# A change to a kernel

A Trainium2 kernel in Tile for eight cores. Each change is traced through the code before it is run; then its result is given, and at the end why.

## The inputs

From the reference program:

~~~python
kernel_name = 'mk_vit_tower_cls_d1_tok_img1024_r4_d35e48'
~~~

The reference program's inputs, by name, type and shape, before any split over the cores:

~~~text
x: bfloat16 [4, 512, 256, 4]
cls_tok: bfloat16 [1, 1, 256]
L0_tok_W0: bfloat16 [512, 256]
L0_tok_W1: bfloat16 [512, 256]
L0_tok_Wo: bfloat16 [256, 512]
L0_attn_Wq1: bfloat16 [256, 256]
L0_attn_Wq2: bfloat16 [256, 256]
L0_attn_Wk1: bfloat16 [256, 256]
L0_attn_Wk2: bfloat16 [256, 256]
L0_attn_Wv: bfloat16 [256, 512]
L0_attn_Wc: bfloat16 [512, 256]
L0_attn_lq1: bfloat16 [16, 16]
L0_attn_lk1: bfloat16 [16, 16]
L0_attn_lq2: bfloat16 [16, 16]
L0_attn_lk2: bfloat16 [16, 16]
L0_ffn_router_w: bfloat16 [64, 256]
L0_ffn_correction_bias: bfloat16 [64]
L0_ffn_up_w: bfloat16 [64, 256, 128]
L0_ffn_down_w: bfloat16 [64, 128, 256]
L0_ffn_shared_up_w: bfloat16 [256, 512]
L0_ffn_shared_down_w: bfloat16 [512, 256]
~~~

## The kernel

This version passes the check below. Parts that the changes do not touch are left out, as marked.

~~~python
import contextlib
import math
import ml_dtypes
import numpy as np
import concourse.bass as bass
import concourse.tile as tile
from concourse import mybir
BF = mybir.dt.bfloat16
F32 = mybir.dt.float32
ALU = mybir.AluOpType
ACTF = mybir.ActivationFunctionType
AX = mybir.AxisListType
LAMBDA_INIT = 0.8 - 0.6 * math.exp(-0.3 * (2 - 1))
LN_EPS = 1e-5
NEG = -1.0e30
BIGMASK = 3.0e38
SAFE = 40.0
BSCALE = 33.0
def input_shard_spec():
    return {"x": (("core_a", "core_b"), None, None, None)}
def _consts():
    ident = np.eye(128, dtype=np.float32)
# ... lines 23 to 36 left out
    mm = np.zeros((2, 128, 64), np.float32)
# ... lines 38 to 58 left out
def kernel(tc, ins, outs):
    nc = tc.nc
    PE, ACT, DVE, POOL, SP = nc.tensor, nc.scalar, nc.vector, nc.gpsimd, nc.sync
    out = outs[0]
    mm = PE.matmul
# ... lines 64 to 69 left out
    with contextlib.ExitStack() as es:
        wp = es.enter_context(tc.sbuf_pool(name="wp", bufs=1))
        ps = es.enter_context(tc.psum_pool(name="ps", bufs=1))
        dr = es.enter_context(tc.tile_pool(name="dr", bufs=1, space=bass.MemoryType.DRAM))
        def PS(dtype=F32):
            return ps.tile([128, 2, 512 if dtype == F32 else 1024], dtype, tag="s", bufs=2, name="pss")
        def P1(shape, dtype=F32, tag="p", name="psx"):
            return ps.tile(shape, dtype, tag=tag, bufs=2 if tag == "p" else 1, name=name + tag)
        def W(shape, dtype, name, tag=None):
            return wp.tile(shape, dtype, name=name, tag=tag or name, bufs=1)
        stt = W([128, st_np.shape[1]], BF, "stt")
        ptt = W([128, pt_np.shape[2]], BF, "ptt")
        rows = W([128, 129], F32, "rows")
        x_sb = W([128, 4, 1024], BF, "x_sb", "t8")
        xv = ins["x"][0].rearrange("(n two) d e -> two n (d e)", two=2)
        wall = W([128, 3, 1024], BF, "wall", "w8")
        w0 = wall[:, 0, :].rearrange("p (t d) -> p t d", t=4)
        w1 = wall[:, 1, :].rearrange("p (t d) -> p t d", t=4)
        wo = wall[:, 2, :].rearrange("p (t e) -> p t e", t=2)
        def xload(eng, H, o):
            p_ = par if o == 0 else 1 - par
            eng.dma_start(
                out=x_sb[:, 2 * H + o, :],
                in_=xv[bass.ds(p_, 1), 128 * H : 128 * H + 128, :].rearrange("o n f -> (o n) f"),
            )
# ... lines 95 to 125 left out
        SP.dma_start(out=cbias[:], in_=ins["L0_ffn_correction_bias"].rearrange("(o f) -> o f", o=1).broadcast_to([128, 64]))
        su = W([128, 2, 512], BF, "su")
        SP.dma_start(out=su[:], in_=ins["L0_ffn_shared_up_w"].rearrange("(p t) e -> p t e", t=2))
        sd = W([128, 4, 256], BF, "sd")
        SP.dma_start(out=sd[:], in_=ins["L0_ffn_shared_down_w"].rearrange("(t p) e -> p t e", p=128))
        wu = W([128, 64, 256], BF, "wu")
        wd = W([128, 64, 256], BF, "wd")
        uv = ins["L0_ffn_up_w"].rearrange("e (p t) i -> p e (t i)", t=2)
        dv = ins["L0_ffn_down_w"].rearrange("e i d -> i e d")
        for dst, v in ((wu, uv), (wd, dv)):
            for g in range(4):
                s = slice(16 * g, 16 * g + 16)
# ... lines 138 to 149 left out
        for _ in range(10):
            mm(out=pz[:], lhsT=wz[:, 0:128], rhs=wz[:], start=True, stop=True)
        wqp = W([128, 2, 8, 4, 32], BF, "wqp")
        wkp = W([128, 2, 8, 4, 32], BF, "wkp")
# ... lines 154 to 160 left out
        LI = 1.0 - LAMBDA_INIT
# ... lines 162 to 175 left out
        for a, pre in enumerate(("Wq", "Wk")):
            pgr = P1([128, 4, 128])
            for s_ in range(2):
                for hf in range(2):
                    for kt in range(2):
                        w_ = wn[pre + str(s_ + 1)][:, kt, 128 * hf : 128 * hf + 128]
                        mm(out=pgr[:, 2 * s_ + hf, :], lhsT=w_, rhs=w_, start=kt == 0, stop=kt == 1)
            for i in range(4):
                r_ = slice(32 * i, 32 * i + 32)
                DVE.tensor_reduce(out=grs[r_, a, :], in_=pgr[r_, :, r_], axis=AX.X, op=ALU.add, apply_absolute_value=True)
        grm = W([128, 2], BF, "grm")
        DVE.tensor_reduce(out=grm[:], in_=grs[:], axis=AX.X, op=ALU.max)
        pf = P1([1, 2, 128], BF, tag="m")
        for a in range(2):
            PE.transpose(out=pf[:, a, :], in_=grm[:, a : a + 1], identity=ident)
        fl = W([1, 2], F32, "fl")
        DVE.tensor_reduce(out=fl[:], in_=pf[:], axis=AX.X, op=ALU.max)
        fbb = W([1, 1], BF, "fbb")
        DVE.tensor_tensor(out=fbb[:], in0=fl[:, 0:1], in1=fl[:, 1:2], op=ALU.add)
        fli = W([1, 1], mybir.dt.int32, "fli")
        DVE.tensor_scalar(out=fli[:], in0=fbb[:], scalar1=SAFE / BSCALE, scalar2=None, op0=ALU.is_gt)
        pnb = P1([128, 1], tag="m")
        mm(out=pnb[:], lhsT=augr, rhs=fbb[:], start=True, stop=True)
        nb = W([128, 1], F32, "nb")
        DVE.tensor_copy(out=nb[:], in_=pnb[:])
        negm = W([128, 8, 256], BF, "negm")
        POOL.tensor_copy(out=negm[:].rearrange("p t c -> p (t c)"), in_=nb[:].broadcast_to([128, 2048]))
        wallt = W([128, 3, 2, 512], BF, "wallt")
        w0t, w1t, xt = (wallt[:, i] for i in range(3))
        wot = W([128, 4, 256], BF, "wot")
        def ecopy(eng, o, i):
            if eng is ACT:
                ACT.copy(out=o, in_=i)
            else:
                DVE.tensor_copy(out=o, in_=i)
        xs = x_sb[:].rearrange("p j (d e) -> p j d e", e=4)
        pwt = PS(BF)[:].rearrange("p a (k t f) -> p a k t f", k=2, t=4)
        for a, wsrc in enumerate((w0, w1)):
            for kt in range(2):
                for t in range(4):
                    PE.transpose(out=pwt[:, a, kt, t, :], in_=wsrc[:, t, kt * 128 : kt * 128 + 128], identity=ident)
        for a in range(2):
            ACT.copy(out=wallt[:, a], in_=pwt[:, a].rearrange("p k t f -> p k (t f)"))
        def at(H, n, k=0):
            return slice(n * H + k, n * H + k + n) if isinstance(H, int) else bass.ds(n * H + k, n)
        def xtr(H):
            pt = P1([128, 2, 2, 128], BF)
            for o in range(2):
                for kt in range(2):
                    PE.transpose(out=pt[:, kt, o, :], in_=xs[:, slice(2 * H + o, 2 * H + o + 1) if isinstance(H, int) else bass.ds(2 * H + o, 1), kt * 128 : kt * 128 + 128, 0].rearrange("p o c -> p (o c)"), identity=ident)
            DVE.tensor_copy(out=xt[:, :, at(H, 256)], in_=pt[:].rearrange("p k j f -> p k (j f)"))
        hid = W([128, 4, 512], BF, "hid")
        grelu = W([128, 4, 512], BF, "grelu")
        def mlp(H):
            c = at(H, 256)
            for e2 in range(2):
                es_ = slice(2 * e2, 2 * e2 + 2)
                pgu = PS()[:].rearrange("p a (e c) -> p a e c", e=2)
                pg, pu = pgu[:, 0], pgu[:, 1]
                for w_, p_ in ((w0t, pg), (w1t, pu)):
                    for u in range(2):
                        et = 2 * e2 + u
                        for kt in range(2):
                            i_ = mm(out=p_[:, u, :], lhsT=w_[:, kt, et * 128 : et * 128 + 128], rhs=xt[:, kt, c], start=kt == 0, stop=kt == 1)
                            if u == 0 and kt == 0 and isinstance(H, int):
                                tc.keep_in_program_order(i_)
                ACT.activation(out=grelu[:, es_, c], in_=pg, func=ACTF.Relu)
                DVE.tensor_tensor(out=hid[:, es_, c], in0=pu, in1=grelu[:, es_, c], op=ALU.mult)
        def wotr():
            pt = P1([128, 4, 2, 128], BF)
            for et in range(4):
                for dt in range(2):
                    PE.transpose(out=pt[:, et, dt, :], in_=wo[:, dt, et * 128 : et * 128 + 128], identity=ident)
            for k, eng in enumerate((ACT, DVE)):
                ecopy(eng, wot[:, 2 * k : 2 * k + 2], pt[:, 2 * k : 2 * k + 2].rearrange("p e d f -> p e (d f)"))
        def rstd_from_var(dst, var, n, scale=1.0, bias=None):
            ACT.activation(out=dst, in_=var, func=ACTF.Ln, scale=scale, bias=(bias if bias is not None else eps_t)[0:n, :])
            ACT.activation(out=dst, in_=dst, func=ACTF.Exp, scale=-0.5)
        mhalf = W([128, 4], F32, "mhalf")
        POOL.memset(mhalf[:], -0.5)
        def rstd_pool(dst, var, n, eps):
            POOL.tensor_scalar(out=dst, in0=var, scalar1=eps, scalar2=None, op0=ALU.add)
            w_ = dst.shape[1]
            POOL.tensor_tensor(out=dst, in0=dst, in1=mhalf[0:n, 0:w_] if len(dst.shape) == 2 else mhalf[0:n, 0:w_].unsqueeze(2), op=ALU.pow)
        hnt = W([128, 2, 512], BF, "hnt")
        def lnh_a(H, x_=""):
            st = []
            for o in range(2):
                bn = W([128, 6], F32, f"bn{x_ or H}{o}")
                mv = W([128, 2], F32, f"mv{x_ or H}{o}")
                ph = P1([128, 256])
                for et in range(4):
                    hc = slice(256 * H + 128 * o, 256 * H + 128 * o + 128) if isinstance(H, int) else bass.ds(256 * H + 128 * o, 128)
                    mm(out=ph[:], lhsT=hid[:, et, hc], rhs=wot[:, et, :], start=et == 0, stop=et == 3)
                DVE.bn_stats(out=bn[:], in_=ph[:])
                DVE.bn_aggr(out=mv[:], in_=bn[:])
                st.append((ph, mv))
            return st
        def lnh_r(H, st, x_=""):
            hn = wp.tile([128, 2, 256], BF, tag="hn", bufs=2, name="hnx")
            rss = [W([128, 1], F32, f"rs{x_ or H}{o}") for o in range(2)]
            nb_ = W([128, 1], F32, f"nbb{x_ or H}")
            for o in range(2):
                rstd_from_var(rss[o][:], st[o][1][:, 1:2], 128)
            (ph0, mv0), (ph1, mv1) = st
            DVE.tensor_scalar(out=hn[:, 0, :], in0=ph0[:], scalar1=mv0[:, 0:1], scalar2=rss[0][:], op0=ALU.subtract, op1=ALU.mult)
            DVE.scalar_tensor_tensor(out=nb_[:], in0=mv1[:, 0:1], scalar=-1.0, in1=rss[1][:], op0=ALU.mult, op1=ALU.mult)
            ACT.activation(out=hn[:, 1, :], in_=ph1[:], func=ACTF.Identity, scale=rss[1][:], bias=nb_[:])
            return hn
        def lnh_b(H, hn):
            ho = hnt[:, :, at(H, 256)].rearrange("p k (a o i) -> p k o a i", o=2, i=64)
            for o in range(2):
                pt = P1([128, 2, 128], BF)
                for kt in range(2):
                    PE.transpose(out=pt[:, kt, :], in_=hn[:, o, kt * 128 : kt * 128 + 128], identity=ident)
                ecopy((DVE, ACT)[o], ho[:, :, o], pt[:].rearrange("p k (a i) -> p k a i", i=64))
        def lnh(H, x_=""):
            lnh_b(H, lnh_r(H, lnh_a(H, x_), x_))
        q2 = W([128, 8, 256], BF, "q2")
        hnt_own = hnt[:].rearrange("p k (j c) -> p k j c", c=128)[:, :, :, 0:64]
        def qproj(H, t4s=(0, 1)):
            for t4 in t4s:
                pq = P1([128, 4, 128])
                for u in range(4):
                    for kt in range(2):
                        mm(
                            out=pq[:, u, :].rearrange("p (j c) -> p j c", c=64),
                            lhsT=wqp[:, kt, 4 * t4 + u, :, :].rearrange("p a b -> p (a b)"),
                            rhs=hnt_own[:, kt, 2 * H : 2 * H + 2, :],
                            start=kt == 0,
                            stop=kt == 1,
                        )
                ts_ = slice(4 * t4, 4 * t4 + 4)
                o = q2[:, ts_, 128 * H : 128 * H + 128]
                DVE.scalar_tensor_tensor(out=o, in0=pq, scalar=0.25, in1=negm[:, ts_, 128 * H : 128 * H + 128], op0=ALU.mult, op1=ALU.add)
        def kproj(H, *t2s):
            for t2 in t2s:
                pk = P1([128, 2, 256])
                for u in range(2):
                    for kt in range(2):
                        mm(
                            out=pk[:, u, :],
                            lhsT=wkp[:, kt, 2 * t2 + u, :, :].rearrange("p a b -> p (a b)"),
                            rhs=hnt[:, kt, 256 * H : 256 * H + 256],
                            start=kt == 0,
                            stop=kt == 1,
                        )
                o = kt_sb[:, 2 * t2 : 2 * t2 + 2, 256 * H : 256 * H + 256]
                if t2 % 2 == 0:
                    ACT.activation(out=o, in_=pk[:], func=ACTF.Identity, bias=rows[:, 0:1])
                else:
                    DVE.tensor_scalar(out=o, in0=pk[:], scalar1=rows[:, 0:1], scalar2=None, op0=ALU.add)
        bnc = W([1, 6], F32, "bnc")
        mvc = W([1, 2], F32, "mvc")
# ... lines 330 to 332 left out
        bdk = W([128, 8, 32], BF, "bdk")
        def clskey():
            tc.keep_in_program_order(DVE.bn_stats(out=bnc[:], in_=cls[:]))
            DVE.bn_aggr(out=mvc[:], in_=bnc[:])
            rstd_from_var(rsc[:], mvc[:, 1:2], 1)
            DVE.tensor_scalar(out=hnc[:], in0=cls[:], scalar1=mvc[:, 0:1], scalar2=rsc[:], op0=ALU.subtract, op1=ALU.mult)
        def clskey_b(x_=""):
            pt = P1([128, 2, 2], BF, tag="m")
            for kt in range(2):
                PE.transpose(out=pt[:, kt, 0:1], in_=hnc[:, kt * 128 : kt * 128 + 128], identity=ident[0:1, 0:1])
            DVE.tensor_copy(out=hnct[:], in_=pt[:, :, 0])
            pkc = P1([128, 8], tag="m")
            for t in range(8):
                for kt in range(2):
                    mm(out=pkc[:, t : t + 1], lhsT=wkp[:, kt, t, :, :].rearrange("p a b -> p (a b)"), rhs=hnct[:, kt : kt + 1], start=kt == 0, stop=kt == 1)
            kcs = W([128, 8], F32, "kcs" + x_)
            DVE.tensor_scalar(out=kcs[:], in0=pkc[:], scalar1=rows[:, 0:1], scalar2=None, op0=ALU.add)
            DVE.tensor_tensor(
                out=bdk[:],
                in0=kcs[:].unsqueeze(2).broadcast_to([128, 8, 32]),
                in1=bdm.rearrange("p (t c) -> p t c", c=32),
                op=ALU.mult,
            )
        xtr(0)
        pz2 = PS()[:, 0]
        for _ in range(3):
            tc.keep_in_program_order(mm(out=pz2, lhsT=wz[:, 0:128], rhs=wz[:], start=True, stop=True))
        unsafe = nc.values_load(fli[0:1, 0:1], min_val=0, max_val=1)
        with tc.If(unsafe > 0):
            wotr()
            with tc.For_i(0, 2) as Hr:
                xtr(Hr)
                mlp(Hr)
                lnh(Hr, "f")
            clskey()
            clskey_b("f")
            mx = W([128, 2, 32], F32, "mx")
            maug = W([128, 2, 8, 4, 32], BF, "maug", "kt8")
            POOL.memset(maug[:], 0.0)
            scs = W([128, 2, 32], F32, "scs")
            with tc.For_i(0, 8) as t:
# ... lines 374 to 382 left out
                kf = W([128, 512], BF, "kf", "xf")
                DVE.tensor_scalar(out=qf[:], in0=pq[:], scalar1=0.25, scalar2=None, op0=ALU.mult)
                ACT.copy(out=kf[:], in_=pk[:])
                for H in range(2):
                    psc = P1([128, 4], tag="m")
                    mm(out=psc[:], lhsT=qf[:, H * 128 : H * 128 + 128], rhs=bdk[:, bass.ds(t, 1), bass.ds(4 * t, 4)].rearrange("p o c -> p (o c)"), start=True, stop=True)
                    DVE.tensor_copy(out=scs[:, H, bass.ds(4 * t, 4)], in_=psc[:])
                    nk = 256 * (H + 1)
                    for i in range(4):
                        p1 = P1([128, nk])
                        r_ = slice(32 * i, 32 * i + 32)
                        mm(out=p1[:], lhsT=qf[r_, H * 128 : H * 128 + 128], rhs=kf[r_, 0:nk], start=True, stop=False)
                        mm(out=p1[:, nk - 256 : nk], lhsT=ident, rhs=mask1, start=False, stop=True)
                        DVE.tensor_reduce(out=mx[:, H, bass.ds(4 * t + i, 1)], in_=p1[:], axis=AX.X, op=ALU.max)
            for H in range(2):
                DVE.tensor_tensor(out=mx[:, H, :], in0=mx[:, H, :], in1=scs[:, H, :], op=ALU.max)
                DVE.tensor_scalar(
                    out=maug[:, H, :, :, 16:17], in0=mx[:, H, :].rearrange("p (t i o) -> p t i o", i=4, o=1), scalar1=-1.0, scalar2=None, op0=ALU.mult
                )
            for t in range(8):
# ... lines 403 to 406 left out
        kt_sb = W([128, 8, 512], BF, "kt_sb", "kt8")
        mlp(0)
        wotr()
        xtr(1)
        rwt = W([128, 2, 64], BF, "rwt")
        def rwtr():
            ptw = P1([128, 2, 64], BF, tag="m")
            for kt in range(2):
                PE.transpose(out=ptw[:, kt, :], in_=rw[:, kt::2], identity=ident[0:64, 0:64])
            DVE.tensor_copy(out=rwt[:], in_=ptw[:])
        def psum_pool(dst, src, w, name):
            while w > 1:
                w //= 2
                o = dst if w == 1 else W([128, 2, 16, w], F32, f"{name}{w}", {16: "yt", 8: "h2"}.get(w, f"hs{w}"))[:]
                tc.keep_in_program_order(POOL.tensor_tensor(out=o, in0=src[:, :, :, 0:w], in1=src[:, :, :, w : 2 * w], op=ALU.add))
                src = o
        wv = W([128, 2, 512], BF, "wv")
        wvm = W([128, 2, 16], F32, "wvm")
        def vproj(H):
            pv = PS()
            for k in range(2):
                j = 2 * H + k
                for kt in range(2):
                    mm(out=pv[:, k, :], lhsT=hnt[:, kt, j * 128 : j * 128 + 128], rhs=wv[:, kt, :], start=kt == 0, stop=kt == 1)
            ACT.copy(out=va[:, 2 * H : 2 * H + 2, :, 0:32], in_=pv[:].rearrange("p k (h c) -> p k h c", c=32))
        lp = W([128, 2, 256], F32, "lp")
        ls = W([128, 2, 16], F32, "ls")
        le = W([128, 2, 16], F32, "le")
        nlam = W([128, 16], F32, "nlam")
        def lam():
            tc.keep_in_program_order(ACT.activation(out=le[:], in_=ls[:], func=ACTF.Exp))
            DVE.scalar_tensor_tensor(out=nlam[:], in0=le[:, 1, :], scalar=-LAMBDA_INIT, in1=le[:, 0, :], op0=ALU.add, op1=ALU.subtract)
        def clsval():
            pvc = P1([32, 512], tag="m")
            for kt in range(2):
                mm(out=pvc[:], lhsT=hnct[:, kt : kt + 1].broadcast_to([128, 32]), rhs=wv[:, kt, :], start=kt == 0, stop=kt == 1)
            vcs = W([32, 512], F32, "vcs", "wvn")
            ACT.copy(out=vcs[:], in_=pvc[:])
            for s in range(2):
                e_s = eye32.rearrange("p (h s) -> p h s", s=2)[:, :, s : s + 1]
                POOL.tensor_tensor(
                    out=bdv[0:32, :, s, 0:32],
                    in0=vcs[:].rearrange("p (h c) -> p h c", c=32),
                    in1=e_s.broadcast_to([32, 16, 32]),
                    op=ALU.mult,
                )
                POOL.tensor_copy(out=bdv[0:32, :, s, 32:33], in_=e_s)
        pT1s = [W([128, 2, 4, 512], BF, f"pTb{i}", tg) for i, tg in enumerate(("t8", "w8"))]
        for i in range(2):
            DVE.memset(pT1s[i][:, :, :, 0:64], 0.0)
# ... lines 457 to 459 left out
        pa = P1([128, 2, 256], tag="a")
        def clsscores(H):
            psc = P1([32, 128], tag="m")
            for t in range(8):
                mm(out=psc[:], lhsT=bdk[:, t, :], rhs=q2[:, t, 128 * H : 128 * H + 128], start=t == 0, stop=t == 7)
            ACT.activation(out=pct[0:32, 128 * H : 128 * H + 128], in_=psc[:], func=ACTF.Exp)
        def resid(H):
            for et in range(4):
                mm(
                    out=pa[:, H, :], lhsT=hid[:, et, H * 256 : H * 256 + 128], rhs=wot[:, et, :], start=(H == 0 and et == 0), stop=False, skip_group_check=True
                )
        def HT(n):
            H, tt = divmod(n, 4)
            return H, tt, (pT0s if H == 0 else pT1s)[tt % 2], 2 * H + 1
        def unit(n, k):
            H, tt, pT, nb_ = HT(n)
            nc_ = 64 + 128 * nb_
            s_ = PS()
            pr = k % 2
            us = (0, 1) if H == 0 else (k // 2,)
            off = 0
            for u in us:
                t = 2 * tt + u
                for j in (nb_,) + tuple(range(nb_)):
                    w_ = 64 if j == nb_ else 128
                    for e in range(2):
                        r_ = slice(32 * (2 * pr + e), 32 * (2 * pr + e) + 32)
                        mm(
                            out=s_[:, e, off : off + w_],
                            lhsT=kt_sb[r_, t, 128 * j : 128 * j + 128],
                            rhs=q2[r_, t, 128 * H + 128 - w_ : 128 * H + 128],
                            start=True,
                            stop=True,
                        )
                    off += w_
            if H == 0:
                ACT.activation(out=pT[:, 2 * pr : 2 * pr + 2, :, 64:256], in_=s_[:, :, 0 : 2 * nc_].rearrange("p s (t c) -> p s t c", t=2), func=ACTF.Exp)
            else:
                ACT.activation(out=pT[:, us[0], 2 * pr : 2 * pr + 2, 64:512], in_=s_[:, :, 0:nc_], func=ACTF.Exp)
        def mask(n, k, eng):
            H, tt, pT, nb_ = HT(n)
            if H == 0:
                dg = pT[:, 2 * k : 2 * k + 2].rearrange("p i t (g c) -> p (i t) g c", c=64)[:, :, 1:3, :]
            else:
                dg = pT[:, k].rearrange("p i (g c) -> p i g c", c=64)[:, :, 1::5, :]
            eng.tensor_tensor(out=dg, in0=dg, in1=mask01.unsqueeze(1).unsqueeze(1).broadcast_to([128, 4, 2, 64]), op=ALU.min)
        ST = [dict() for _ in range(8)]
        def pv(n):
            H, tt, pT, nb_ = HT(n)
            c = slice(128 * H, 128 * H + 128)
            ng = nb_ + 1
            py = P1([128, 2, 4, 33])
            ST[n]["py"] = py
            for u in range(2):
                t = 2 * tt + u
                mm(
                    out=py[:, u].rearrange("p s c -> p (s c)"), lhsT=pct[:, c], rhs=bdv_f[:, t * 132 : t * 132 + 132], start=u == 0, stop=False, skip_group_check=True
                )
            for u in range(2):
                for g in range(ng):
                    for i in range(4):
                        mm(
                            out=py[:, u, i, :],
                            lhsT=(pT[:, i, u] if H == 0 else pT[:, u, i])[:, 128 * ((g + 1) % ng) : 128 * ((g + 1) % ng) + 128],
                            rhs=va[:, g, 4 * tt + 2 * u + i // 2, :],
                            start=False,
                            stop=g == ng - 1,
                            skip_group_check=True,
                        )
        def comb(n):
            H, tt, pT, nb_ = HT(n)
            pyv = ST[n]["py"][:].rearrange("p t s c -> p (t s) c")
            rec = wp.tile([128, 8], F32, tag="rec", bufs=2, name="rec")
            DVE.reciprocal(out=rec[:], in_=pyv[:, :, 32])
            recv = rec[:].rearrange("p (h s) -> p h s", s=2)
            DVE.tensor_tensor(out=recv[:, :, 1], in0=recv[:, :, 1], in1=nlam[:, 4 * tt : 4 * tt + 4], op=ALU.mult)
            yn = wp.tile([128, 8, 32], F32, tag="yn", bufs=2, name="yn")
            DVE.tensor_tensor(out=yn[:], in0=pyv[:, :, 0:32], in1=rec[:].unsqueeze(2).broadcast_to([128, 8, 32]), op=ALU.mult)
            ynv = yn[:].rearrange("p (h s) c -> p h s c", s=2)
            y = wp.tile([128, 4, 32], F32, tag="ycur", bufs=3, name="ycur")
            DVE.tensor_tensor(out=y[:], in0=ynv[:, :, 0, :], in1=ynv[:, :, 1, :], op=ALU.add)
            sq = wp.tile([128, 4, 32], F32, tag="sq", bufs=2, name="sq")
            (DVE if n == 7 else POOL).tensor_tensor(out=sq[:], in0=y[:], in1=y[:], op=ALU.mult)
            ST[n]["y"], ST[n]["sq"] = y, sq
        def ssr(n):
            ss = wp.tile([128, 4], F32, tag="ss", bufs=3, name="ss")
            DVE.tensor_reduce(out=ss[:], in_=ST[n]["sq"][:], axis=AX.X, op=ALU.add)
            ST[n]["ss"] = ss
        def ybf(n):
            ss, y = ST[n]["ss"], ST[n]["y"]
            rstd_from_var(ss[:], ss[:], 128, bias=epsh)
            yb = wp.tile([128, 4, 32], BF, tag="yb", bufs=3, name="yb")
            DVE.scalar_tensor_tensor(
                out=yb[:], in0=y[:], scalar=LI * math.sqrt(32.0), in1=ss[:].unsqueeze(2).broadcast_to([128, 4, 32]), op0=ALU.mult, op1=ALU.mult
            )
            ST[n]["yb"] = yb
        def trp(n):
            H, tt, pT, nb_ = HT(n)
            ptr = P1([128, 128], BF, tag="m")
            PE.transpose(out=ptr[:], in_=ST[n]["yb"][:].rearrange("p h c -> p (h c)"), identity=ident)
            DVE.tensor_copy(out=yt[:, tt, 128 * H : 128 * H + 128], in_=ptr[:])
        def wcm(n):
            H, tt, pT, nb_ = HT(n)
            mm(out=pa[:, H, :], lhsT=yt[:, tt, 128 * H : 128 * H + 128], rhs=wc[:, tt, :], start=False, stop=tt == 3, skip_group_check=True)
        cq = {}
        def clsq_a():
            pvt = P1([128, 4], tag="m")
            for ct in range(4):
                for kt in range(2):
                    mm(out=pvt[:, ct : ct + 1], lhsT=wv[:, kt, 128 * ct : 128 * ct + 128], rhs=hnct[:, kt : kt + 1], start=kt == 0, stop=kt == 1)
            nlt = W([128, 4, 4], F32, "nlt")
            DVE.tensor_tensor(
                out=nlt[:], in0=nlam[:].rearrange("p (a b) -> p a b", b=4), in1=hsel.unsqueeze(1).broadcast_to([128, 4, 4]), op=ALU.mult
            )
            ol = W([128, 4], F32, "ol")
            DVE.tensor_reduce(out=ol[:], in_=nlt[:], axis=AX.X, op=ALU.add)
            ycl = W([128, 4], F32, "ycl")
            DVE.scalar_tensor_tensor(out=ycl[:], in0=ol[:], scalar=1.0, in1=pvt[:], op0=ALU.add, op1=ALU.mult)
            sqc = W([128, 4], F32, "sqc")
            DVE.tensor_tensor(out=sqc[:], in0=ycl[:], in1=ycl[:], op=ALU.mult)
            cq["y"], cq["sq"] = ycl, sqc
        def clsq_b():
            ycl, sqc = cq["y"], cq["sq"]
            pvr = P1([128, 4], tag="m")
            mm(out=pvr[:], lhsT=ones32, rhs=sqc[:], start=True, stop=True)
            ssc = W([128, 4], F32, "ssc")
            rstd_from_var(ssc[:], pvr[:], 128)
            DVE.scalar_tensor_tensor(out=yt[:, :, 256:257], in0=ycl[:].unsqueeze(2), scalar=LI, in1=ssc[:].unsqueeze(2), op0=ALU.mult, op1=ALU.mult)
        def clsq_c():
            pc = P1([1, 256], tag="m")
            for ct in range(4):
                mm(out=pc[:], lhsT=yt[:, ct, 256:257], rhs=wc[:, ct, :], start=ct == 0, stop=ct == 3)
            DVE.tensor_tensor(out=h2[0:1, 2, :], in0=pc[:], in1=cls[:], op=ALU.add)
            ln2_a(2)
        NTS = (129, 128)
        xf = W([128, 3, 256], BF, "xf")
        xfts = [W([128, 2, 130], BF, f"xft{H}") for H in range(2)]
        def ln2_a(q):
            n = 128 if q < 2 else 1
            src = pa[:, q, :] if q < 2 else h2[0:1, 2, :]
            bn2 = W([128, 6], F32, f"bn2{q}")
            mv2 = W([128, 2], F32, f"mv2{q}")
            rs2 = W([128, 1], F32, f"rs2{q}")
            DVE.bn_stats(out=bn2[0:n, :], in_=src)
            DVE.bn_aggr(out=mv2[0:n, :], in_=bn2[0:n, :])
            rstd_from_var(rs2[0:n, :], mv2[0:n, 1:2], n)
            DVE.tensor_scalar(out=xf[0:n, q, :], in0=src, scalar1=mv2[0:n, 0:1], scalar2=rs2[0:n, :], op0=ALU.subtract, op1=ALU.mult)
        def ln2_b(H):
            pt = P1([128, 2, 130], BF, tag="m")
            for kt in range(2):
                PE.transpose(out=pt[:, kt, 0:128], in_=xf[:, H, kt::2], identity=ident)
                if H == 0:
                    PE.transpose(out=pt[:, kt, 128:129], in_=xf[0:1, 2, kt::2], identity=ident[0:1, 0:1])
            DVE.tensor_copy(out=xfts[H][:, :, 0 : NTS[H]], in_=pt[:, :, 0 : NTS[H]])
            ACT.copy(out=h2[:, H, :], in_=pa[:, H, :])
        BIG = -3.0e38
        cbss = [None, None]
        def route(H):
            nq = 2 - H
            xft = xfts[H]
            def lvl(shape, name, dtype=F32):
                return W(shape, dtype, f"{name}_{H}", "rt_" + name)
            ns = [128, 1][:nq]
            ee = lvl([128, nq, 64], "ee")
            pl = P1([128, 2, 64], tag="m")
            for q in range(nq):
                for kt in range(2):
                    l = xft[:, kt, 0:128] if q == 0 else xft[:, kt, 128:129].broadcast_to([128, 128])
                    mm(out=pl[:, q, :], lhsT=l, rhs=rwt[:, kt, :], start=kt == 0, stop=kt == 1)
            sc = lvl([128, nq, 64], "sc")
            ACT.activation(out=ee[:], in_=pl[:, 0:nq, :], func=ACTF.Exp, scale=-1.0)
            ACT.activation(out=ee[:], in_=ee[:], func=ACTF.Ln, bias=1.0)
            ACT.activation(out=sc[:], in_=ee[:], func=ACTF.Exp, scale=-1.0)
            sfc = lvl([128, nq, 64], "sfc")
            DVE.tensor_tensor(out=sfc[:], in0=sc[:], in1=cbias[:].unsqueeze(1).broadcast_to([128, nq, 64]), op=ALU.add)
            yield
            sv = sfc[:].rearrange("p q (g e) -> p (q g) e", e=8)
            G = 8 * nq
            hi, lo = lvl([128, G, 4], "hi1"), lvl([128, G, 4], "lo1")
            DVE.tensor_tensor(out=hi[:], in0=sv[:, :, 0:4], in1=sv[:, :, 4:8], op=ALU.max)
            DVE.tensor_tensor(out=lo[:], in0=sv[:, :, 0:4], in1=sv[:, :, 4:8], op=ALU.min)
            w = 4
            while w > 1:
                w //= 2
                nh, x2, l2, nl = (lvl([128, G, w], f"{a}{w}") for a in ("nh", "x2", "l2", "nl"))
                DVE.tensor_tensor(out=nh[:], in0=hi[:, :, 0:w], in1=hi[:, :, w : 2 * w], op=ALU.max)
                DVE.tensor_tensor(out=x2[:], in0=hi[:, :, 0:w], in1=hi[:, :, w : 2 * w], op=ALU.min)
                DVE.tensor_tensor(out=l2[:], in0=lo[:, :, 0:w], in1=lo[:, :, w : 2 * w], op=ALU.max)
                DVE.tensor_tensor(out=nl[:], in0=x2[:], in1=l2[:], op=ALU.max)
                hi, lo = nh, nl
            gs = lvl([128, nq, 8], "gs")
# ... lines 651 to 656 left out
            for q in range(nq):
                DVE.max(out=g8[:, q, :], in_=gs[:, q, :])
            DVE.memset(g8[:, :, 4:8], BIG)
            for q in range(nq):
                DVE.match_replace(out=g8r[:, q, :], in_to_replace=g8[:, q, :], in_values=gs[:, q, :], imm_value=-2.0e38)
            DVE.tensor_tensor(out=gm[:], in0=g8r[:], in1=gs[:], op=ALU.not_equal)
            DVE.tensor_tensor(
                out=msk[:].rearrange("p q (g e) -> p q g e", e=8),
                in0=sfc[:].rearrange("p q (g e) -> p q g e", e=8),
                in1=gm[:].unsqueeze(3).broadcast_to([128, nq, 8, 8]),
                op=ALU.mult,
            )
            yield
            for q in range(nq):
                DVE.max(out=m8[:, q, :], in_=msk[:, q, :])
                DVE.match_replace(out=mr[:, q, :], in_to_replace=m8[:, q, :], in_values=msk[:, q, :], imm_value=-2.0e38)
            DVE.tensor_tensor(out=sel[:], in0=mr[:], in1=msk[:], op=ALU.not_equal)
            DVE.tensor_tensor(out=cw[:], in0=sel[:], in1=sc[:], op=ALU.mult)
            DVE.tensor_reduce(out=den[:, 0:nq], in_=cw[:], axis=AX.X, op=ALU.add)
            DVE.tensor_scalar(out=den[:, 0:nq], in0=den[:, 0:nq], scalar1=1e-20, scalar2=1.0 / 2.5, op0=ALU.add, op1=ALU.mult)
            DVE.reciprocal(out=den[:, 0:nq], in_=den[:, 0:nq])
            DVE.tensor_tensor(out=cbf[:], in0=cw[:], in1=den[:, 0:nq].unsqueeze(2).broadcast_to([128, nq, 64]), op=ALU.mult)
            ct_ps = P1([64, 130], BF, tag="m")
            for q in range(nq):
                n = ns[q]
                PE.transpose(out=ct_ps[:, q * 128 : q * 128 + n], in_=cbf[0:n, q, :], identity=ident[0:n, 0:n])
            ctb = lvl([64, 130], "ctb", BF)
            NT = NTS[H]
            DVE.tensor_copy(out=ctb[:, 0:NT], in_=ct_ps[:, 0:NT])
            cdr = dr.tile([64, NT], BF, name=f"cdr{H}")
            SP.dma_start(out=cdr[:], in_=ctb[:, 0:NT])
            cbs = []
            for g in range(4):
                cbg = wp.tile([128, 16, NT], BF, tag=("grelu", "wqp", "negm", "wkp")[g], bufs=1, name=f"cbg{H}")
                SP.dma_start(
                    out=cbg[:].rearrange("p e t -> p (e t)"),
                    in_=cdr[16 * g : 16 * g + 16, :].rearrange("e t -> (e t)").rearrange("(o f) -> o f", o=1).broadcast_to([128, 16 * NT]),
                )
                cbs.append(cbg)
            cbss[H] = cbs
        psum_pool(wvm[:].unsqueeze(3), wvn[:].rearrange("p t (h c) -> p t h c", c=32), 32, "wvs")
        POOL.tensor_scalar(out=wvm[:], in0=wvm[:], scalar1=1.0 / 32, scalar2=None, op0=ALU.mult)
        for kt in range(2):
            POOL.tensor_tensor(
                out=wv[:, kt, :].rearrange("p (h c) -> p h c", c=32),
                in0=wvn[:, kt, :].rearrange("p (h c) -> p h c", c=32),
                in1=wvm[:, kt, :].unsqueeze(2).broadcast_to([128, 16, 32]),
                op=ALU.subtract,
            )
        POOL.tensor_tensor(out=lp[:, 0, :], in0=lam_in[:, 0, :], in1=lam_in[:, 1, :], op=ALU.mult)
        POOL.tensor_tensor(out=lp[:, 1, :], in0=lam_in[:, 2, :], in1=lam_in[:, 3, :], op=ALU.mult)
        def rplace(H, places):
            m = []
            for tg, n in places:
                t_ = W([128, n, 130 - 2 * H], BF, f"r{H}{tg}", tg)
                m += [(t_, k) for k in range(n)]
            return m
        rmap = [None, None]
        rmap[0] = rplace(0, (("pTa0", 12), ("pTa1", 12), ("t8", 24), ("w8", 20)))
        rmap[1] = rplace(1, (("qbd", 56), ("wallt", 12)))
        GU = (3, 4)
        def ups(H, g):
            NT = NTS[H]
            w_ = GU[H]
            e0 = 2 * w_ * g
            pu = PS()
            n = min(2 * w_, 68 - e0)
            for u in range(n):
                e = e0 + u
                for kt in range(2):
                    l = su[:, kt, e * 128 : e * 128 + 128] if e < 4 else wu[:, e - 4, kt * 128 : kt * 128 + 128]
                    c_ = NT * (u % w_)
                    mm(out=pu[:, u // w_, c_ : c_ + NT], lhsT=l, rhs=xfts[H][:, kt, 0:NT], start=kt == 0, stop=kt == 1)
            t_, k = rmap[H][e0]
            if n == 2 * w_:
                o = t_[:, k : k + n, 0:NT].rearrange("p (a u) c -> p a u c", a=2)
                ACT.activation(out=o, in_=pu[:, :, 0 : w_ * NT].rearrange("p a (u c) -> p a u c", c=NT), func=ACTF.Relu)
            else:
                assert n <= w_
                ACT.activation(out=t_[:, k : k + n, 0:NT], in_=pu[:, 0, 0 : n * NT].rearrange("p (u c) -> p u c", c=NT), func=ACTF.Relu)
        psum_pool(ls[:].unsqueeze(3), lp[:].rearrange("p s (h c) -> p s h c", c=16), 16, "lps")
        clskey()
        st0 = lnh_a(0)
        hn0 = lnh_r(0, st0)
        mlp(1)
        clskey_b()
        lnh_b(0, hn0)
        rwtr()
        ET = mybir.EngineType
        if True:
            qproj(0, (0,))
            kproj(0, 0, 1)
            unit(0, 0)
            qproj(0, (1,))
            st1 = lnh_a(1)
            lam()
            unit(0, 1)
            clsval()
            unit(1, 0)
            mask(0, 0, DVE)
            hn1 = lnh_r(1, st1)
            vproj(0)
            clsscores(0)
            mask(0, 1, DVE)
            unit(1, 1)
            lnh_b(1, hn1)
            kproj(0, 2)
            pv(0)
            mask(1, 0, DVE)
            kproj(0, 3)
            comb(0)
            mask(1, 1, DVE)
            clsq_a()
            qproj(1, (0,))
            ssr(0)
            for n in (2, 3):
                unit(n, 0)
                pv(n - 1)
                unit(n, 1)
                mask(n, 0, DVE)
                comb(n - 1)
                ybf(n - 2)
                mask(n, 1, DVE)
                kproj(1, n - 2)
                ssr(n - 1)
                trp(n - 2)
                if n == 2:
                    clsq_b()
                    resid(0)
                    qproj(1, (1,))
                else:
                    clsscores(1)
                    vproj(1)
                wcm(n - 2)
            unit(4, 0)
            for n in (4, 5, 6, 7):
                unit(n, 1)
                if n > 4:
                    mask(n - 1, 1, DVE)
                pv(n - 1)
                ybf(n - 2)
                unit(n, 2)
                trp(n - 2)
                comb(n - 1)
                mask(n, 0, DVE)
                wcm(n - 2)
                unit(n, 3)
                ssr(n - 1)
                if n == 4:
                    resid(1)
                    clsq_c()
                    kproj(1, 2, 3)
                elif n == 5:
                    ln2_a(0)
                elif n == 6:
                    ln2_b(0)
                    for _ in route(0):
                        pass
                if n < 7:
                    unit(n + 1, 0)
            mask(7, 1, DVE)
            pv(7)
            ybf(6)
            comb(7)
            trp(6)
            ups(0, 0)
            ssr(7)
            ybf(7)
            wcm(6)
            ups(0, 1)
            trp(7)
            ups(0, 2)
            wcm(7)
            ln2_a(1)
            ups(0, 3)
            ups(0, 4)
            ln2_b(1)
        pos = [P1([128, 2, 130], tag="p", name="po") for _ in range(2)]
        def downs(H, g, cbs):
            NT = NTS[H]
            t_, k_ = rmap[H][4 * g]
            r = t_[:, k_ : k_ + 4, 0:NT]
            hh = wp.tile([128, 4, 130], BF, tag="hh", bufs=4, name="hh")
            if g == 0:
                DVE.tensor_tensor(out=hh[:, :, 0:NT], in0=r, in1=r, op=ALU.mult)
            else:
                k = 4 * g - 4
                tt = wp.tile([128, 4, 130], BF, tag="tt", bufs=2, name="tt")
                DVE.tensor_tensor(out=tt[:, :, 0:NT], in0=r, in1=cbs[k // 16][:, k % 16 : k % 16 + 4, :], op=ALU.mult)
                DVE.tensor_tensor(out=hh[:, :, 0:NT], in0=tt[:, :, 0:NT], in1=r, op=ALU.mult)
            for u in range(4):
                e = 4 * g + u
                for dt in range(2):
                    l = sd[:, e, dt * 128 : dt * 128 + 128] if g == 0 else wd[:, e - 4, dt * 128 : dt * 128 + 128]
                    mm(out=pos[H][:, dt, 0:NT], lhsT=l, rhs=hh[:, u, 0:NT], start=(e == 0 and dt == 0), stop=e == 67, skip_group_check=True)
        every = W([128, 2, 8, 256], BF, "every", "kt8")
        ov = out[:, 1:513, :].rearrange("b (q p r) d -> q r p b d", q=2, r=2)
        def tail(H):
            NT = NTS[H]
            ot = W([128, 2, 130], BF, f"ot{H}")
            ACT.copy(out=ot[:, :, 0:NT], in_=pos[H][:, :, 0:NT])
            fin = W([128, 256], BF, f"fin{H}")
            pt = P1([128, 2, 128], BF, tag="m")
            for dt in range(2):
                PE.transpose(out=pt[:, dt, :], in_=ot[:, dt, 0:128], identity=ident)
            DVE.tensor_tensor(out=fin[:], in0=pt[:].rearrange("p d f -> p (d f)"), in1=h2[:, H, :], op=ALU.add)
            with tc.collective(replica_groups=[list(range(8))], shared_outs=[every[:, H]], sems=1) as cc:
                (recv,) = cc.sems
                cc.remote_dma_broadcast_einops(every[:, H], fin[:], remote_sem=recv, repeat="R p f -> S p R f")
                cc.wait_inc(recv, 16, acquire=[every[:, H]])
            ev = every[:, H].rearrange("p (b r) d -> r p b d", r=2)
            for r in range(2):
                (SP, ACT)[r].dma_start(out=ov[H, r], in_=ev[r])
            if H == 0:
                finc = W([1, 256], BF, "finc")
                ptc = P1([1, 2, 128], BF, tag="m")
                for dt in range(2):
                    PE.transpose(out=ptc[:, dt, :], in_=ot[:, dt, 128:129], identity=ident)
                DVE.tensor_tensor(out=finc[:], in0=ptc[:].rearrange("p d f -> p (d f)"), in1=h2[0:1, 2, :], op=ALU.add)
                SP.dma_start(out=out[:, 0, :], in_=finc[:].unsqueeze(1).broadcast_to([1, 4, 256]))
        cb0 = cbss[0]
        for _ in route(1):
            pass
        cb1 = cbss[1]
        for g in range(5, 12):
            ups(0, g)
        for g in range(5):
            downs(0, g, cb0)
        for g in range(9):
            ups(1, g)
            for k in (5 + 2 * g, 6 + 2 * g):
                if k < 17:
                    downs(0, k, cb0)
        tail(0)
        for g in range(17):
            downs(1, g, cb1)
        tail(1)
~~~

## The check

Each version is built for the chip and then run in the instruction-level simulator with its race detector on. The run must end, and the outputs must be finite and agree with the reference within bounds. A version can fail by a data race, a semaphore race, a deadlock, NaN or inf, wrong values, a read of memory that it has not written, or a refusal by the build. The simulator fills memory that was never written with NaN and refuses most reads of bytes that still belong to an earlier tile. Tile gives a tile its slot at its first write; tiles of one tag take their slots in the order in which the code first writes them, while other ready work may be reordered; a deadlock over slots is found when the kernel is built. The race detector takes semaphore waits and drains, with what follows from them, as order. Queue order serves between TensorE's matmuls and transposes, except in the row-tile case below; on another engine it does not order a compute instruction's write after an earlier compute instruction's read, whatever the distance. It also counts as data races, when nothing orders them, two engines on one PSUM bank and 32-partition quadrant, reads included; two matmuls from different row tiles of one tiling mode into one bank and quadrant; and two Pool instructions in which different Q7 cores both read or both write the same 16 partitions, the cores being counted from each operand's start partition. A wait on an engine's compute instruction covers its earlier compute instructions. Most reads of SBUF or PSUM bytes last written under another tensor's name are refused, padding included.

## Change 1, to the kernel above

~~~diff
--- before.py
+++ after.py
@@ -715,18 +715,26 @@
         rmap[0] = rplace(0, (("pTa0", 12), ("pTa1", 12), ("t8", 24), ("w8", 20)))
         rmap[1] = rplace(1, (("qbd", 56), ("wallt", 12)))
         GU = (3, 4)
-        def ups(H, g):
-            NT = NTS[H]
-            w_ = GU[H]
-            e0 = 2 * w_ * g
+        def ups_mm(H, out, e):
+            for kt in range(2):
+                l = su[:, kt, e * 128 : e * 128 + 128] if e < 4 else wu[:, e - 4, kt * 128 : kt * 128 + 128]
+                mm(out=out, lhsT=l, rhs=xfts[H][:, kt, 0 : NTS[H]], start=kt == 0, stop=kt == 1)
+        def ups1(H, e0):
+            NT, w_ = NTS[H], GU[H]
+            pu = P1([128, 512])
+            for u in range(w_):
+                ups_mm(H, pu[:, NT * u : NT * u + NT], e0 + u)
+            t_, k = rmap[H][e0]
+            DVE.tensor_scalar(
+                out=t_[:, k : k + w_, 0:NT], in0=pu[:, 0 : w_ * NT].rearrange("p (u c) -> p u c", c=NT), scalar1=0.0, scalar2=None, op0=ALU.max
+            )
+        def ups(H, e0):
+            NT, w_ = NTS[H], GU[H]
             pu = PS()
             n = min(2 * w_, 68 - e0)
             for u in range(n):
-                e = e0 + u
-                for kt in range(2):
-                    l = su[:, kt, e * 128 : e * 128 + 128] if e < 4 else wu[:, e - 4, kt * 128 : kt * 128 + 128]
-                    c_ = NT * (u % w_)
-                    mm(out=pu[:, u // w_, c_ : c_ + NT], lhsT=l, rhs=xfts[H][:, kt, 0:NT], start=kt == 0, stop=kt == 1)
+                c_ = NT * (u % w_)
+                ups_mm(H, pu[:, u // w_, c_ : c_ + NT], e0 + u)
             t_, k = rmap[H][e0]
             if n == 2 * w_:
                 o = t_[:, k : k + n, 0:NT].rearrange("p (a u) c -> p a u c", a=2)
@@ -734,7 +742,146 @@
             else:
                 assert n <= w_
                 ACT.activation(out=t_[:, k : k + n, 0:NT], in_=pu[:, 0, 0 : n * NT].rearrange("p (u c) -> p u c", c=NT), func=ACTF.Relu)
-        psum_pool(ls[:].unsqueeze(3), lp[:].rearrange("p s (h c) -> p s h c", c=16), 16, "lps")
+        clskey()
+        st0 = lnh_a(0)
+        hn0 = lnh_r(0, st0)
+        mlp(1)
+        clskey_b()
+        lnh_b(0, hn0)
+        rwtr()
+        ET = mybir.EngineType
+        if True:
+            qproj(0, (0,))
+            kproj(0, 0, 1)
+            unit(0, 0)
+            qproj(0, (1,))
+            st1 = lnh_a(1)
+            lam()
+            unit(0, 1)
+            clsval()
+            unit(1, 0)
+            mask(0, 0, DVE)
+            hn1 = lnh_r(1, st1)
+            vproj(0)
+            clsscores(0)
+            mask(0, 1, DVE)
+            unit(1, 1)
+            lnh_b(1, hn1)
+            kproj(0, 2)
+            pv(0)
+            mask(1, 0, DVE)
+            kproj(0, 3)
+            comb(0)
+            mask(1, 1, DVE)
+            clsq_a()
+            qproj(1, (0,))
+            ssr(0)
+            for n in (2, 3):
+                unit(n, 0)
+                pv(n - 1)
+                unit(n, 1)
+                mask(n, 0, DVE)
+                comb(n - 1)
+                ybf(n - 2)
+                mask(n, 1, DVE)
+                kproj(1, n - 2)
+                ssr(n - 1)
+                trp(n - 2)
+                if n == 2:
+                    clsq_b()
+                    resid(0)
+                    qproj(1, (1,))
+                else:
+                    clsscores(1)
+                    vproj(1)
+                wcm(n - 2)
+            unit(4, 0)
+            for n in (4, 5, 6, 7):
+                unit(n, 1)
+                if n > 4:
+                    mask(n - 1, 1, DVE)
+                pv(n - 1)
+                if n != 5:
+                    ybf(n - 2)
+                unit(n, 2)
+                if n != 5:
+                    trp(n - 2)
+                comb(n - 1)
+                mask(n, 0, DVE)
+                if n != 5:
+                    wcm(n - 2)
+                unit(n, 3)
+                ssr(n - 1)
+                if n == 4:
+                    ybf(3)
+                    clsq_c()
+                    kproj(1, 2, 3)
+                    trp(3)
+                    resid(1)
+                    wcm(3)
+                    ln2_a(0)
+                elif n == 5:
+                    ln2_b(0)
+                    for _ in route(0):
+                        pass
+                if n < 7:
+                    unit(n + 1, 0)
+                if n > 5:
+                    for k in range(4):
+                        ups1(0, 12 * (n - 6) + 3 * k)
+            mask(7, 1, DVE)
+            pv(7)
+            ybf(6)
+            comb(7)
+            trp(6)
+            ups(0, 24)
+            ssr(7)
+            ybf(7)
+            wcm(6)
+            ups(0, 30)
+            trp(7)
+            ups(0, 36)
+            wcm(7)
+            ln2_a(1)
+            ups(0, 42)
+            ln2_b(1)
+        def rplace(H, places):
+            m = []
+            for tg, n in places:
+                t_ = W([128, n, 130 - 2 * H], BF, f"r{H}{tg}", tg)
+                m += [(t_, k) for k in range(n)]
+            return m
+        rmap = [None, None]
+        rmap[0] = rplace(0, (("pTa0", 12), ("pTa1", 12), ("t8", 24), ("w8", 20)))
+        rmap[1] = rplace(1, (("qbd", 56), ("wallt", 12)))
+        GU = (3, 4)
+        def ups_mm(H, out, e):
+            for kt in range(2):
+                l = su[:, kt, e * 128 : e * 128 + 128] if e < 4 else wu[:, e - 4, kt * 128 : kt * 128 + 128]
+                mm(out=out, lhsT=l, rhs=xfts[H][:, kt, 0 : NTS[H]], start=kt == 0, stop=kt == 1)
+        def ups1(H, e0):
+            NT, w_ = NTS[H], GU[H]
+            pu = P1([128, 512])
+            for u in range(w_):
+                ups_mm(H, pu[:, NT * u : NT * u + NT], e0 + u)
+            t_, k = rmap[H][e0]
+            DVE.tensor_scalar(
+                out=t_[:, k : k + w_, 0:NT], in0=pu[:, 0 : w_ * NT].rearrange("p (u c) -> p u c", c=NT), scalar1=0.0, scalar2=None, op0=ALU.max
+            )
+        def ups(H, e0):
+            NT, w_ = NTS[H], GU[H]
+            pu = PS()
+            n = min(2 * w_, 68 - e0)
+            for u in range(n):
+                c_ = NT * (u % w_)
+                ups_mm(H, pu[:, u // w_, c_ : c_ + NT], e0 + u)
+            t_, k = rmap[H][e0]
+            if n == 2 * w_:
+                o = t_[:, k : k + n, 0:NT].rearrange("p (a u) c -> p a u c", a=2)
+                ACT.activation(out=o, in_=pu[:, :, 0 : w_ * NT].rearrange("p a (u c) -> p a u c", c=NT), func=ACTF.Relu)
+            else:
+                assert n <= w_
+                ACT.activation(out=t_[:, k : k + n, 0:NT], in_=pu[:, 0, 0 : n * NT].rearrange("p (u c) -> p u c", c=NT), func=ACTF.Relu)
         clskey()
         st0 = lnh_a(0)
         hn0 = lnh_r(0, st0)
@@ -878,12 +1025,12 @@
         for _ in route(1):
             pass
         cb1 = cbss[1]
-        for g in range(5, 12):
-            ups(0, g)
+        for e in range(48, 68, 6):
+            ups(0, e)
         for g in range(5):
             downs(0, g, cb0)
         for g in range(9):
-            ups(1, g)
+            ups(1, 8 * g)
             for k in (5 + 2 * g, 6 + 2 * g):
                 if k < 17:
                     downs(0, k, cb0)
~~~

### Trace

1. The diff, hunk by hunk.
- Hunk 1: `ups(H, g)` becomes `ups(H, e0)`. New helpers are `ups_mm` and `ups1`; `ups1` takes a PSUM tile of tag "p" and writes `rmap` tiles from DVE.
- Hunk 2: the line `psum_pool(ls[:].unsqueeze(3), ...)` goes. In its place comes a whole main block (`clskey()` through `ln2_b(1)`) with the new schedule, then a second copy of `rplace`, `rmap`, `GU`, `ups_mm`, `ups1`, `ups`. The old `clskey() / st0 = lnh_a(0) / ...` stays below as context.
- Hunk 3: late calls become `ups(0, e)` for e = 48, 54, 60, 66 and `ups(1, 8 * g)`.

2. How many main blocks run? The added text ends just before the context lines `clskey()`, `st0 = lnh_a(0)`, `hn0 = lnh_r(0, st0)`. Hunk 3 starts at old line 878 and new line 1025, an offset of 147. Hunk 2 alone takes the offset from 8 to 147, so nothing between them was removed. The old block, from `mlp(1)` to its own `ln2_b(1)`, is still there. The attention part is therefore traced twice.

3. Operands of `ups1`. `pu = P1([128, 512])` is F32, 2048 bytes, one bank. With H=0, 3 × 129 = 387 columns fit. DVE reads PSUM and writes bf16 to SBUF, one PSUM input, which is legal. Each column range has its own start/stop pair, finished before the next begins, so clearing the bank's bits loses no open sum. No fault here.

4. Expert coverage in the first block. n = 6 gives e0 = 0, 3, 6, 9 and n = 7 gives 12, 15, 18, 21. Then `ups(0, 24)`, 30, 36, 42 cover 24 to 47, and the late calls cover 48 to 67 (the last with n = 2). Places are 12, 12, 24, 20: groups of 3 divide 12; groups of 6 divide 24; 48 to 67 lie in "w8". Taken alone, the intended schedule covers all 68.

5. Expert coverage with the old block. Its calls are still `ups(0, 0)`, `ups(0, 1)`, `ups(0, 2)`, `ups(0, 3)`, `ups(0, 4)`, now with e0 = 0 to 4 and n = 6. They write experts 0 to 9 only, in the second `r0pTa0`. `rmap` was rebound by the second `rplace`, so `downs(0, 2, cb0)` reads experts 8 to 11, of which 10 and 11 in the new tile are unwritten, and `downs(0, 3, ...)` reads the second `r0pTa1`, which nothing writes. This is a read of unwritten memory, late in the program.

6. Who writes `ls`? `lam()` does `ACT.activation(out=le[:], in_=ls[:], func=ACTF.Exp)`. The only printed writer was `psum_pool(ls[:].unsqueeze(3), ...)`, now removed; `lp` is still written by POOL but nobody reduces it. Lines 457 to 459 are left out and might touch other tiles, but the printed text has no writer. `nlam` would come from unwritten bytes. This is a second unwritten read, and an early one.

7. Slots: does running the block twice agree with tags whose slot changes hands inside it? `rplace` gives `r0pTa0` the tag "pTa0", bufs=1, and `HT` gives H = 0 units `pT0s[tt % 2]`. The definition of `pT0s` is left out, but `pT1s` is printed: `W(..., f"pTb{i}", tg)` for tags "t8" and "w8". The first `r0t8` shares "t8" with `pT1s[0]`.
- First block: units 4 and 6 write `pT1s[0]`; `pv(6)` reads it.
- First block, after `pv(7)`: `ups(0, 24)` gives `rmap[0][24]`, which is the first `r0t8`, k = 0. Its first write needs the "t8" slot, so it waits for the release of `pT1s[0]`.
- Second block: `unit(4, 0)` calls `HT(4)` and writes the same Python tile `pT1s[0]` again; `pv(4)` and `pv(6)` read it. The release depends on all accessors, so it stands after these.

8. Could the scheduler simply run the second block's units first? `ups(0, 24)` takes its `pu` from `PS()`, tag "s", bufs=2. Its matmuls write `pu`, and only the ACT Relu into `r0t8` reads it. That Relu waits for the "t8" slot, so this `pu` is never released. `ups(0, 30)`, 36 and 42 each take a further `PS()` tile and also write `r0t8` (k = 6, 12, 18). With two slots, the tiles of 24 and 30 hold both, and the one of 36 waits. The second block's `unit(0, 0)` also calls `PS()`, and tiles of one tag are first written in code order, so its `s_` stands behind those of 36 and 42. `unit(4, 0)` is later still. The cycle is: `r0t8` waits on the release of `pT1s[0]`; that waits on the second `unit(4, 0)`; that waits on an "s" slot; that waits on the Relu into `r0t8`. No reordering breaks it, because the chain is data and slot order only.

9. Other places of the same kind. In the first block `route(0)` at n = 5 writes `cbg` on "grelu", "wqp", "negm", "wkp", while the second block's `mlp(1)`, `qproj` and `kproj` still use the `grelu`, `wqp`, `negm` and `wkp` tiles. Those DMAs wait for the second block too. If `pT0s` uses "pTa0"/"pTa1", as the `rplace` tags suggest, `ups1` stalls sooner: its eight "p" tiles over two slots block the second `qproj(0, (0,))`. That part rests on an unseen line; step 8 does not.

10. Remaining: `pa` is written again with `start=(H == 0 and et == 0)`. The second `resid(0)` clears the bank's written bits, so sums restart; harmless beside the rest. Re-made `W` tiles such as "bn00" or "kcs" hand over in order, since each earlier one has its last reader before the next writer.

11. Weighing. The version cannot pass: step 8 is a slot cycle on every schedule, and it is found at build time, before any instruction runs. Steps 5 and 6 are certain unwritten reads that would show in the run, unless the builder itself refuses such reads, on which the Trainium skill does not say. The forecast is that the build reports a deadlock over slots, with the unwritten read of `ls` as the runner-up.

Verdict before the run: it deadlocks (chance of passing: 2 in 100).

### Result

The version deadlocked.

~~~text
concourse.bass_interp.DeadlockException: Deadlock detected!
Tile every_2862 (needed by I-3344, InstRemoteDMABroadcastHostgenTriggerAnt from kernel.py::1010) is waiting for a slot of tag 'kt8' of pool 'wp' (bufs=1); all of that tag's slots are held by kt_sb_521.
Tile r0pTa0_592 (needed by I-1476, InstTensorScalarPtr from kernel.py::728) is waiting for a slot of tag 'pTa0' of pool 'wp' (bufs=1); all of that tag's slots are held by pTa0_198.
Tile psxp_1485 (needed by I-1486, InstMatmult from kernel.py::721) is waiting for a slot of tag 'p' of pool 'ps' (bufs=2); all of that tag's slots are held by psxp_1469, psxp_1477.
Tile r0t8_594 (needed by I-1684, InstActivation from kernel.py::741) is waiting for a slot of tag 't8' of pool 'wp' (bufs=1); all of that tag's slots are held by pTb0_568.
Tile pss_1709 (needed by I-1710, InstMatmult from kernel.py::721) is waiting for a slot of tag 's' of pool 'ps' (bufs=2); all of that tag's slots are held by pss_1671, pss_1692.
Tile cbg0_1355 (needed by I-1356, InstDMACopy from kernel.py::691) is waiting for a slot of tag 'grelu' of pool 'wp' (bufs=1); all of that tag's slots are held by grelu_268.
Tile cbg0_1357 (needed by I-1358, InstDMACopy from kernel.py::691) is waiting for a slot of tag 'wqp' of pool 'wp' (bufs=1); all of that tag's slots are held by wqp_176.
Tile cbg0_1359 (needed by I-1360, InstDMACopy from kernel.py::691) is waiting for a slot of tag 'negm' of pool 'wp' (bufs=1); all of that tag's slots are held by negm_244.
Tile cbg0_1361 (needed by I-1362, InstDMACopy from kernel.py::691) is waiting for a slot of tag 'wkp' of pool 'wp' (bufs=1); all of that tag's slots are held by wkp_177.
If the tiles on a line above must be live at the same time, raise bufs= for their tag or give some of them another tag.
Core 0, ins I-1487, InstMatmult from kernel.py::721 deadlocked waiting for instruction I-1486, InstMatmult from kernel.py::721 to start in instruction I-1487
[cut]
~~~

## Trying a fix

Step 8 found it: r0t8_594 waits on pTb0_568, pss_1709 on pss_1671 and pss_1692; step 9 covers r0pTa0_592 and the cbg0 tiles. The message is cut. The repair must remove the second definitions and old schedule, and restore the `ls` reduction of step 6.

~~~diff
--- before.py
+++ after.py
@@ -706,4 +706,5 @@
         POOL.tensor_tensor(out=lp[:, 0, :], in0=lam_in[:, 0, :], in1=lam_in[:, 1, :], op=ALU.mult)
         POOL.tensor_tensor(out=lp[:, 1, :], in0=lam_in[:, 2, :], in1=lam_in[:, 3, :], op=ALU.mult)
+        psum_pool(ls[:].unsqueeze(3), lp[:].rearrange("p s (h c) -> p s h c", c=16), 16, "lps")
         def rplace(H, places):
             m = []
@@ -846,137 +847,4 @@
             ups(0, 42)
             ln2_b(1)
-        def rplace(H, places):
-            m = []
-            for tg, n in places:
-                t_ = W([128, n, 130 - 2 * H], BF, f"r{H}{tg}", tg)
-                m += [(t_, k) for k in range(n)]
-            return m
-        rmap = [None, None]
-        rmap[0] = rplace(0, (("pTa0", 12), ("pTa1", 12), ("t8", 24), ("w8", 20)))
-        rmap[1] = rplace(1, (("qbd", 56), ("wallt", 12)))
-        GU = (3, 4)
-        def ups_mm(H, out, e):
-            for kt in range(2):
-                l = su[:, kt, e * 128 : e * 128 + 128] if e < 4 else wu[:, e - 4, kt * 128 : kt * 128 + 128]
-                mm(out=out, lhsT=l, rhs=xfts[H][:, kt, 0 : NTS[H]], start=kt == 0, stop=kt == 1)
-        def ups1(H, e0):
-            NT, w_ = NTS[H], GU[H]
-            pu = P1([128, 512])
-            for u in range(w_):
-                ups_mm(H, pu[:, NT * u : NT * u + NT], e0 + u)
-            t_, k = rmap[H][e0]
-            DVE.tensor_scalar(
-                out=t_[:, k : k + w_, 0:NT], in0=pu[:, 0 : w_ * NT].rearrange("p (u c) -> p u c", c=NT), scalar1=0.0, scalar2=None, op0=ALU.max
-            )
-        def ups(H, e0):
-            NT, w_ = NTS[H], GU[H]
-            pu = PS()
-            n = min(2 * w_, 68 - e0)
-            for u in range(n):
-                c_ = NT * (u % w_)
-                ups_mm(H, pu[:, u // w_, c_ : c_ + NT], e0 + u)
-            t_, k = rmap[H][e0]
-            if n == 2 * w_:
-                o = t_[:, k : k + n, 0:NT].rearrange("p (a u) c -> p a u c", a=2)
-                ACT.activation(out=o, in_=pu[:, :, 0 : w_ * NT].rearrange("p a (u c) -> p a u c", c=NT), func=ACTF.Relu)
-            else:
-                assert n <= w_
-                ACT.activation(out=t_[:, k : k + n, 0:NT], in_=pu[:, 0, 0 : n * NT].rearrange("p (u c) -> p u c", c=NT), func=ACTF.Relu)
-        clskey()
-        st0 = lnh_a(0)
-        hn0 = lnh_r(0, st0)
-        mlp(1)
-        clskey_b()
-        lnh_b(0, hn0)
-        rwtr()
-        ET = mybir.EngineType
-        if True:
-            qproj(0, (0,))
-            kproj(0, 0, 1)
-            unit(0, 0)
-            qproj(0, (1,))
-            st1 = lnh_a(1)
-            lam()
-            unit(0, 1)
-            clsval()
-            unit(1, 0)
-            mask(0, 0, DVE)
-            hn1 = lnh_r(1, st1)
-            vproj(0)
-            clsscores(0)
-            mask(0, 1, DVE)
-            unit(1, 1)
-            lnh_b(1, hn1)
-            kproj(0, 2)
-            pv(0)
-            mask(1, 0, DVE)
-            kproj(0, 3)
-            comb(0)
-            mask(1, 1, DVE)
-            clsq_a()
-            qproj(1, (0,))
-            ssr(0)
-            for n in (2, 3):
-                unit(n, 0)
-                pv(n - 1)
-                unit(n, 1)
-                mask(n, 0, DVE)
-                comb(n - 1)
-                ybf(n - 2)
-                mask(n, 1, DVE)
-                kproj(1, n - 2)
-                ssr(n - 1)
-                trp(n - 2)
-                if n == 2:
-                    clsq_b()
-                    resid(0)
-                    qproj(1, (1,))
-                else:
-                    clsscores(1)
-                    vproj(1)
-                wcm(n - 2)
-            unit(4, 0)
-            for n in (4, 5, 6, 7):
-                unit(n, 1)
-                if n > 4:
-                    mask(n - 1, 1, DVE)
-                pv(n - 1)
-                ybf(n - 2)
-                unit(n, 2)
-                trp(n - 2)
-                comb(n - 1)
-                mask(n, 0, DVE)
-                wcm(n - 2)
-                unit(n, 3)
-                ssr(n - 1)
-                if n == 4:
-                    resid(1)
-                    clsq_c()
-                    kproj(1, 2, 3)
-                elif n == 5:
-                    ln2_a(0)
-                elif n == 6:
-                    ln2_b(0)
-                    for _ in route(0):
-                        pass
-                if n < 7:
-                    unit(n + 1, 0)
-            mask(7, 1, DVE)
-            pv(7)
-            ybf(6)
-            comb(7)
-            trp(6)
-            ups(0, 0)
-            ssr(7)
-            ybf(7)
-            wcm(6)
-            ups(0, 1)
-            trp(7)
-            ups(0, 2)
-            wcm(7)
-            ln2_a(1)
-            ups(0, 3)
-            ups(0, 4)
-            ln2_b(1)
         pos = [P1([128, 2, 130], tag="p", name="po") for _ in range(2)]
         def downs(H, g, cbs):
~~~

With one schedule left, every earlier holder of a tag has its last reader before the expert tiles take the slot, and experts 0 to 67 are each written once. `ls` again has its writer before `lam()`. The new risk is the moved order the doubled block hid: the early `ybf(3)`, `resid(1)` and `route(0)`. Traced, `ssr(3)` precedes `ybf(3)` and `kproj(1, 2, 3)` precedes `route(0)`, so a pass is likely. Chance of passing: 92 in 100.

The patched version passed the check.

The run confirms one schedule builds and passes; the patched version was not run on a chip. The patch cures the fault and keeps the new schedule. The restored `ls` reduction mends a second fault that no run tested alone. The forecast's claim about every earlier holder of a tag rests on left-out lines for "pTa0" and "pTa1", where the definitions of the earlier tiles are not printed; there the message, which names `pTa0_198` as the holder of 'pTa0', and the passing run support it. One correction: the forecast's "early `ybf(3)`, `resid(1)` and `route(0)`" is false for `resid(1)`, which the change moves later, behind `clsq_c()`, `kproj(1, 2, 3)` and `trp(3)`.

## Why change 1 failed

A slot passes on only when its holder is released, and Tile makes that release depend on all accessors in the traced program, the second copy's included. Tiles of one tag are first written in code order, so reordering cannot bring the second copy forward. Before the change the units ran once, and the first `ups` call stood after `pv(7)`, the last reader of the `pT` tiles.

On a chip. The build stops while the instructions are being ordered, so no program exists and nothing reaches a chip.

The trace in hindsight. Steps 2, 7 and 8 decided it: an offset of 147 showed the old block kept, and the "t8"/"s" cycle followed. The message confirms it: `ups(0, 24)` and `ups(0, 30)` fit `pss_1671` and `pss_1692`, `ups(0, 36)` fits `pss_1709`.

Step 9 rested on the left-out `pT0s`; the message settles that doubt, naming `pTa0_198` and a stall at the third `ups1`, and confirms its four `cbg` waits. The line for `every_2862`, which no step predicted, is a consequence: `tail` comes after both copies, so that wait is no part of the cycle.

The second faults, `ls` without a printed writer (step 6) and experts 10 and 11 plus the second `r0pTa1` unwritten (step 5), were never reached by a run. The patched version has neither: it restores `psum_pool(ls[:]...)`, and the one schedule with the late `ups(0, e)` calls covers experts 0 to 67.

To carry over. When a diff inserts a rewritten schedule, use the hunk offsets to check that the old copy was removed; if both remain, look for tiles that take over a tag's slot in the first copy while the second copy still uses the earlier holder.
